# A change to a kernel

A Trainium2 kernel in raw Bass. Each change is traced through the code before it is run; then its result is given, and at the end why.

## The inputs

From the reference program:

~~~python
kernel_name = 'mk_flamingo_gated_d2_seqx_r2_f53e9f'
~~~

The reference program's inputs, by name, type and shape:

~~~text
x: float32 [8, 512, 512]
ctx_1024: float32 [8, 120, 512]
mask_BxS2_ik0: int32 [8, 120]
g_xattn: float32 [2]
g_ffn: float32 [2]
L0_xattn_W_q: float32 [512, 512]
L0_xattn_W_k: float32 [512, 512]
L0_xattn_W_v: float32 [512, 512]
L0_xattn_W_o: float32 [512, 512]
L0_ffn_Wc: float32 [512, 32, 4]
L0_ffn_bc: float32 [32, 4]
L0_ffn_W1: float32 [32, 4, 512, 32]
L0_ffn_b1: float32 [32, 4, 32]
L0_ffn_W2: float32 [32, 4, 512, 32]
L0_ffn_b2: float32 [32, 4, 512]
L1_xattn_Wq: float32 [512, 512]
L1_xattn_bq: float32 [512]
L1_xattn_Wk: float32 [512, 512]
L1_xattn_bk: float32 [512]
L1_xattn_Wv: float32 [512, 512]
L1_xattn_bv: float32 [512]
L1_xattn_Wo: float32 [512, 512]
L1_xattn_bo: float32 [512]
L1_ffn_W_r: float32 [512, 512]
L1_ffn_W_k: float32 [512, 512]
L1_ffn_W_v: float32 [512, 512]
L1_ffn_mu_r: float32 [512]
L1_ffn_mu_k: float32 [512]
~~~

## The kernel

This version passes the check below. Parts that the changes do not touch are left out, as marked.

~~~python
from contextlib import ExitStack
import concourse.bass as bass
import numpy as np
from concourse import mybir
ALU = mybir.AluOpType
ACT = mybir.ActivationFunctionType
AX = mybir.AxisListType
F32 = mybir.dt.float32
F32R = mybir.dt.float32r
I32 = mybir.dt.int32
P = 128
B, T, D = 8, 512, 512
S2 = 120
H, DK = 16, 32
C = D // P
NT = T // P
HJ = P // DK
ES, EF, G = 128, 32, 32
NG = B * T // G
GB = T // G
GT = P // G
NTILE = B * NT
EJ = P // EF
EK = ES // EJ
# ... lines 25 to 29 left out
def f(ap):
    return ap.bitcast(F32)
LN_STEPS = 4
class Steps:
    def __init__(self, eng, sem, base=0):
        self.eng, self.sem, self.base, self.n = eng, sem, base, 0
    def count(self, ins):
        ins.then_inc(self.sem, 1)
        self.n += 1
    def link(self, ins):
        self.count(ins)
        self.eng.wait_ge(self.sem, self.base + self.n)
def tools(nc, ctx):
    def sb(name, shape, dt=F32):
        return ctx.enter_context(nc.sbuf_tensor(name, shape, dt))
    def banks(*names):
        return {n: ctx.enter_context(nc.psum_tensor(n, [P, 512], F32)) for n in names}
    sems = []
    def sem(name):
        sems.append(nc.alloc_semaphore(name=name))
        return sems[-1]
    def clear():
        nc.clear_and_free_semaphores(sems)
        nc.all_engine_barrier()
    ctx.callback(clear)
    return sb, banks, sem
# ... lines 56 to 62 left out
        last = pe.matmul(out, al, bh, start=False, stop=(c == C - 1))
    return last
def keys_and_values(nc, ctx_t, weights, biases, mask, mask_t, x, kh_d, kl_d, v_d, xn_d):
    N = B * S2
    HALF = N // 2
    with ExitStack() as ctx:
        sb, banks, sem = tools(nc, ctx)
        raw = sb("kv_raw", [P, 4, C, D])
# ... lines 71 to 84 left out
        ps = banks("kv_p0", "kv_p1", "kv_p2", "kv_p3")
        NB = 4
        full = [sem(f"kv_full{i}") for i in range(NB)]
# ... lines 88 to 94 left out
        x_in, x_st = [sem(f"kv_x_in{i}") for i in range(2)], [sem(f"kv_x_st{i}") for i in range(2)]
        const, ve_done, rstd_done, xn_done = (sem("kv_" + s) for s in ("const", "ve_done", "rstd_done", "xn_done"))
        chain, pchain = sem("kv_chain"), sem("kv_pchain")
        bank = [ps[f"kv_p{i}"] for i in range(NB)]
# ... lines 99 to 309 left out
            def _(pe):
                for n, (lay, kind, u) in enumerate(units):
                    i = 2 * lay + (kind == "v")
                    if n:
                        pe.wait_ge(lo_done, C * (i + 2))
                    if n >= NB:
                        was, of, k = units[n - NB]
                        read_out = v_done if of == "v" else k_raw if was else k_lo
                        pe.wait_ge(read_out, k + 1 + (8 if of == "v" and was else 0))
                    if kind == "k":
                        m, half = u // 2, u % 2
                        cols = slice(half * HALF, (half + 1) * HALF)
                        last = three_passes(
                            pe, bank[n % NB][:, 0:HALF],
                            lambda c: (wh[:, i, c, m * P:(m + 1) * P], wl[:, i, c, m * P:(m + 1) * P]),
                            lambda c: (ch[:, c, cols], cl[:, c, cols]),
                            None if n else lambda c: pe.wait_ge(lo_done, C + c + 1))
                    else:
                        cols = slice(u * S2, (u + 1) * S2)
                        last = three_passes(pe, bank[n % NB][0:S2, :],
                                            lambda c: (ch[:, c, cols], cl[:, c, cols]),
                                            lambda c: (wh[:, i, c, :], wl[:, i, c, :]))
                    last.then_inc(full[n % NB], 1)
class Uses:
    def __init__(self, before, turn, last, after=(), first=None):
        self.before, self.turn, self.last, self.after = before, turn, last, after
        self.first = turn if first is None else first
# ... lines 337 to 349 left out
def attention(nc, lay, io):
    route, merge = lay == 0, lay == 1
    if route:
        S = Uses(["max"] * C + ["score"], ["score"] * 3 + ["bc"] + ["max"] * C + ["score"], ["score"] * 3 + ["bc"])
# ... lines 354 to 358 left out
    else:
        S = Uses(["ln1"] + ["max"] * C + ["score"], ["score"] * 3 + ["ln1", "bc"] + ["max"] * C + ["score"],
# ... lines 361 to 365 left out
    XS = 3 if merge else 2
    TQ = T // 4
    WV = (("w", W), ("v", V))
    TW = (("t", TB), ("w", W))
    with ExitStack() as ctx:
        sb, banks, sem = tools(nc, ctx)
# ... lines 372 to 377 left out
        xn = sb(n_("xn"), [P, NT, D])
# ... lines 379 to 389 left out
        part = sb(n_("part"), [P, 1])
# ... lines 391 to 402 left out
            chosen = sb(n_("chosen"), [P, NT, ES])
# ... lines 404 to 409 left out
            rp = sb(n_("rp"), [ES, NT, GT, D])
# ... lines 411 to 413 left out
        ps = banks(*(n_("b" + b) for b in names))
        bank = {k: ps[n_("b" + k)] for k in names}
        full, free = {k: sem(n_("full_" + k)) for k in names}, {k: sem(n_("free_" + k)) for k in names}
        x_in, x_st = sem(n_("x_in")), sem(n_("x_st"))
# ... lines 418 to 436 left out
        def turns(eng, turn, last=1):
# ... lines 438 to 444 left out
        with nc.Block() as block:
# ... lines 446 to 625 left out
                def turn(i):
                    last = last_turn(i)
                    if route and not first_turn(i):
                        power(i - 1)
                    if merge and not last:
                        power(i + 1)
                        add_bias(i + 1)
                    for g in range(C):
                        pool.wait_ge(a_hi, C * i + g + 1)
                        pool.tensor_tensor(atl[:, g], pvs[:, g], f(ath[:, g]), ALU.subtract).then_inc(a_lo, 1)
                    if merge and not last:
                        pool.wait_ge(full["m"], M.n(i, "sum", 0) + 1)
                        weigh_sums(i + 1)
# ... lines 639 to 642 left out
            def _(act):
# ... lines 644 to 648 left out
                def first_norm(i, cs):
                    for c in cs:
                        k, use = turned(i, c)
                        act.wait_ge(full[k], use + 1)
                        act.activation(xth[:, c], bank[k][:, :], ACT.Copy).then_inc(xt_hi, 1)
                def second_norm(i, cs):
                    for c in cs:
                        k, uses = TW[c % 2]
                        act.wait_ge(full[k], uses.n(i, "ln2", c // 2) + 1)
                        act.activation(ath[:, c], bank[k][:, :], ACT.Copy).then_inc(yt_hi, 1)
                def queries(i, ms):
                    for m in ms:
                        k, uses = WV[m % 2]
# ... lines 662 to 673 left out
                def high_parts(i):
                    hi, raw = ((wqh, raw_q), (woh, raw_o))[i]
# ... lines 676 to 747 left out
            def _(dve):
                steps = Steps(dve, dchain)
                def low_parts(i):
                    hi, lo, raw = ((wqh, wql, raw_q), (woh, wol, raw_o))[i]
# ... lines 752 to 757 left out
                def variance(steps, count, ins):
                    steps.link(ins)
                    steps.count(dve.memset(mark[:, NT:NT + 1], 0.0))
                    for t in range(NT):
                        ins = dve.bn_aggr(mv[:, t, :], stats[:, t, :])
# ... lines 763 to 773 left out
                def merged(steps, i, j, t):
                    k, uses = TW[t % 2]
# ... lines 776 to 794 left out
                def queries(j, ms):
                    for m in ms:
                        k = WV[m % 2][0]
                        dve.wait_ge(q_hi, C * j + m + 1)
                        src, dst = bank[k][:, :], ql[:, m]
                        if merge:
                            ins = dve.scalar_tensor_tensor(out=dst, in0=src, scalar=bq[:, m:m + 1], in1=f(qh[:, m]),
                                                           op0=ALU.add, op1=ALU.subtract)
                        else:
                            ins = dve.tensor_tensor(dst, src, f(qh[:, m]), ALU.subtract)
# ... lines 805 to 815 left out
                if merge:
# ... lines 817 to 819 left out
                    for t in range(NT):
                        ins = merged(steps, None, 0, t)
# ... lines 822 to 858 left out
                def turn(i):
# ... lines 860 to 871 left out
                    elif not last:
                        for t in range(NT):
                            ins = merged(steps, i, j, t)
# ... lines 875 to 897 left out
                    for t in range(NT):
                        k, uses = WV[t % 2]
# ... lines 900 to 907 left out
                        if route:
                            dve.wait_ge(free[k], uses.n(i, "o", t // 2) + 1)
                            ins = statistics(steps, xs[:, i % XS], t)
# ... lines 911 to 922 left out
            def _(pe):
                def first_norm(i, cs):
# ... lines 925 to 928 left out
                    for c in cs:
                        if merge:
                            k, use = f"s{c}", S.n(i, "ln1", 0)
                        else:
                            k, uses = TW[c % 2]
                            use = uses.n(i, "ln1", c // 2)
                        pe.wait_ge(free[k], use)
# ... lines 936 to 939 left out
                def second_norm(i, cs):
                    pe.wait_ge(normed, NT * i)
                    for c in cs:
                        k, uses = TW[c % 2]
                        pe.wait_ge(free[k], uses.n(i, "ln2", c // 2))
# ... lines 945 to 948 left out
                def first_ready(i):
                    def ready(c):
                        k, use = (f"s{c}", S.n(i, "ln1", 0)) if merge else \
                            (TW[c % 2][0], TW[c % 2][1].n(i, "ln1", c // 2))
                        pe.wait_ge(free[k], use + 1)
# ... lines 954 to 956 left out
                def queries(i, m):
                    k, uses = WV[m % 2]
                    pe.wait_ge(free[k], uses.n(i, "q", m // 2))
                    cols = slice(m * P, (m + 1) * P)
# ... lines 961 to 978 left out
                def scores(i, j, g):
                    use = S.n(i, "score", g - 1)
                    if g == 0:
                        pe.wait_ge(k_in, 16 * (j + 1))
                        for k, uses in WV:
                            pe.wait_ge(free[k], uses.n(i, "q", 1) + 1)
                    for b in range(HJ):
                        pe.wait_ge(free[f"s{b}"], use)
                    for n, rhs in enumerate((qh[:, g], ql[:, g], qh[:, g], mt[:, :])):
                        if g == 0 and n == 3:
                            pe.wait_ge(free["t"], TB.n(i, "mt", 0) + 1)
                        for b in range(HJ):
                            at = slice(b * DK, (b + 1) * DK)
                            lhs = kbd[at, g, b * S2:(b + 1) * S2] if n < 2 else (kl if n == 2 else mpick)[at, g, :]
                            ins = pe.matmul(bank[f"s{b}"][0:S2, :], lhs, rhs[at], start=(n == 0), stop=(n == 3))
                            if n == 3:
                                ins.then_inc(full[f"s{b}"], 1)
                def merge_tile(i, j, t):
                    k, uses = TW[t % 2]
                    if t == 0:
                        pe.wait_ge(permb_in, 16 * (j + 1))
                    pe.wait_ge(free[k], uses.n(i, "merge", t // 2))
                    out, cols = bank[k], slice(t * P, (t + 1) * P)
                    pe.matmul(out[:, :], permb[:, cols], b2h[:, :], start=True, stop=False, skip_group_check=True)
                    pe.matmul(out[:, :], permb[:, cols], b2l[:, :], start=False, stop=False, skip_group_check=True)
                    pe.wait_ge(rp_in[t], 16 * (j + 1))
                    for a in range(GT):
                        col = t * P + a * G
                        last = pe.matmul(out[a * G:(a + 1) * G, :], f(permb[:, col:col + G]), rp[:, t, a, :],
                                         start=False, stop=True, skip_group_check=True)
# ... lines 1009 to 1033 left out
                def choices(i):
                    pe.wait_ge(permed, i)
                    pe.wait_ge(free["t"], TB.n(i, "chosen", 0))
                    for t in range(NT):
                        last = pe.transpose(bank["t"][:, t * ES:(t + 1) * ES], perm[:, t * P:(t + 1) * P], ident[:, :])
                    last.then_inc(full["t"], 1)
                def turn(i):
                    last_, tail = last_turn(i), route and not first_turn(i)
                    merging = merge and not last_
                    def values(g):
                        for b in range(HJ):
                            pe.wait_ge(free[f"s{b}"], (S.n(i, "score", g - 1) if g else S.n(prior(i), "score", -1)) + 1)
                        if g == 0:
                            pe.wait_ge(free["m"], M.n(i, "sum", 0))
# ... lines 1048 to 1050 left out
                        for q in range(C):
                            for a in range(HJ):
                                ins = pe.matmul(bank["m"][a * DK:(a + 1) * DK, 0:TQ], sums[:, g, q, :],
                                                pr[:, (HJ * g + a) % RING, q * TQ:(q + 1) * TQ],
                                                start=(g == 0 and q == 0), stop=(g == C - 1 and q == C - 1),
                                                skip_group_check=True)
                        if g == C - 1:
                            ins.then_inc(full["m"], 1)
                        pe.wait_ge(free["v"], V.n(i, "pv", g))
                        for a in range(HJ):
                            h = HJ * g + a
                            ins = pe.matmul(bank["v"][a * DK:(a + 1) * DK, :], v[:, h * DK:(h + 1) * DK],
                                            pr[:, h % RING, :], start=True, stop=True)
                        ins.then_inc(full["v"], 1)
                    def spread(g):
                        k = f"s{g}"
                        pe.wait_ge(free[k], S.n(i, "bc", 0))
                        if g == 0:
                            pe.wait_ge(free["m"], M.n(i, "sum", 0) + 1)
                        for q in range(C):
                            ins = pe.matmul(bank[k][:, q * TQ:(q + 1) * TQ], bc[:, g, q, :], rx[:, :], start=True,
                                            stop=True)
                        ins.then_inc(full[k], 1)
# ... lines 1074 to 1076 left out
                    elif route and not last_:
# ... lines 1078 to 1083 left out
                    elif route and not last_:
# ... lines 1085 to 1101 left out
                    for g in range(C):
                        spread(g)
# ... lines 1104 to 1115 left out
                    for t in range(NT):
                        k, uses = WV[t % 2]
                        pe.wait_ge(free[k], uses.n(i, "o", t // 2))
                        out, cols = bank[k][:, :], slice(t * P, (t + 1) * P)
                        for m in range(C):
                            if t == 0:
                                pe.wait_ge(a_lo, C * i + m + 1)
                            pe.matmul(out, ath[:, m, cols], woh[:, m, :], start=(m == 0), stop=False)
                            pe.matmul(out, ath[:, m, cols], wol[:, m, :], start=False, stop=False)
                            ins = pe.matmul(out, atl[:, m, cols], woh[:, m, :], start=False, stop=(m == C - 1))
                            if m == C - 1:
                                ins.then_inc(full[k], 1)
                            if not last_:
                                if t < 2:
                                    max_tile(i, i + 1, 2 + t, m)
                                if t == NT - 1 and m == 0:
                                    max_rows(i)
                                if t == NT - 1 and m == 1:
                                    scores(i, i + 1, 0)
                turns(pe, turn)
                if route:
                    second_norm(B, range(C))
                    logits(B)
# ... lines 1139 to 1395 stand in the diff
        if c < 2:
            return 0 if i is None else i + 1
        return 0 if i is None else 3 * i + 1
    def out_use(i, t):
        return 3 * i + 1 + t // 2 + (0 if last_turn(i) else 1)
    last_turn = lambda i: isinstance(i, int) and i == B - 1
    with ExitStack() as ctx:
        sb, banks, sem = tools(nc, ctx)
        wh, wl = sb("f_wh", [P, 3, C, D], F32R), sb("f_wl", [P, 3, C, D], F32R)
        ident, mhalf = sb("f_ident", [P, P]), sb("f_mhalf", [P, NT])
        mu, gate = sb("f_mu", [P, 2, C]), sb("f_gate", [P, 1])
        x4 = sb("f_x4", [P, 4, NT, D])
        xn = sb("f_xn", [P, NT, D])
        stats, mv = sb("f_stats", [P, NT, 6]), sb("f_mv", [P, NT, 2])
        mark = sb("f_mark", [P, 1])
        ve, rstd = sb("f_ve", [P, NT]), sb("f_rstd", [P, NT])
        xt, dif = sb("f_xt", [P, C, T + 1]), sb("f_dif", [P, C, T])
        mix = sb("f_mix", [P, 2, 2, T])
        xm = [[sb(f"f_xm{a}{b}", [P, C, T], F32R) for b in "hl"] for a in "kr"]
        ka, kk = sb("f_ka", [P, 2, T]), sb("f_kk", [P, 2, T])
        kh, kl = sb("f_kh", [P, C, T], F32R), sb("f_kl", [P, C, T], F32R)
        th, tmp = sb("f_th", [P, NT, D]), sb("f_tmp", [P, 2, D])
        names = [f"f_{a}{b}" for a in "tkrv" for b in range(2)]
        bank = banks(*names)
        full, free = {k: sem(k + "_full") for k in names}, {k: sem(k + "_free") for k in names}
        w_in, c_in, x_in, x_st = [sem(f"f_w_in{i}") for i in range(3)], sem("f_c_in"), sem("f_x_in"), sem("f_x_st")
# ... lines 1422 to 1428 left out
        with nc.Block() as block:
            @block.sync
            def _(sp):
                def load_x(j):
                    sp.dma_start(x4[:, j % 4], io["x"][j].rearrange("(t p) d -> p t d", p=P)).then_inc(x_in, 16)
                load_x(0)
                for i in range(2):
                    sp.dma_start(mu[:, i, :], io["mu"][i]).then_inc(c_in, 16)
                sp.dma_start(gate[:, :], io["gate"].partition_broadcast(P)).then_inc(c_in, 16)
                for i in range(3):
                    sp.dma_start(raws[i], io["w"][i].rearrange("(c p) n -> p c n", p=P)).then_inc(w_in[i], 16)
                sp.wait_ge(x_in, 16)
                load_x(1)
                def turn(i):
                    if not isinstance(i, int):
                        sp.wait_ge(x_st, 16 * i)
                        sp.sem_inc(stored, 1)
                        sp.wait_ge(xn_done, NT * (i + 2))
                        load_x(i + 2)
                    sp.wait_ge(out_done, NT * (i + 1))
                    sp.dma_start(io["out"][i].rearrange("(t p) d -> p t d", p=P), x4[:, i % 4]).then_inc(x_st, 16)
                with sp.Fori(0, B - 2) as i:
                    turn(i)
                turn(B - 2)
                turn(B - 1)
                sp.wait_ge(x_st, 16 * B)
            @block.gpsimd
            def _(pool):
                steps = Steps(pool, fchain)
                steps.link(pool.memset(ident[:, :], 0.0))
                pool.affine_select(out=ident[:, :], in_=ident[:, :], compare_op=ALU.not_equal, fill=1.0, base=0,
                                   pattern=[[-1, P]], channel_multiplier=1)
                steps.link(pool.memset(mhalf[:, :], -0.5))
                pool.memset(xt[:, :, 0:1], 0.0)
                pool.drain().then_inc(const, 1)
                def power(j):
                    pool.wait_ge(ve_done, j + 1)
                    pool.tensor_tensor(rstd[:, :], ve[:, :], mhalf[:, :], ALU.pow).then_inc(rstd_done, 1)
                def mixes(j, a):
                    for c in range(C):
                        pool.wait_ge(mix_hi[a], C * j + c + 1)
                        pool.tensor_tensor(xm[a][1][:, c], mix[:, a, c % 2], f(xm[a][0][:, c]), ALU.subtract)\
                            .then_inc(mix_lo[a], 1)
                power(0)
                mixes(0, 0)
                mixes(0, 1)
                def turn(i):
                    if not last_turn(i):
                        power(i + 1)
                    for m in range(C):
                        pool.wait_ge(free[f"f_k{m % 2}"], 2 * i + m // 2 + 1)
                        if m >= 2:
                            pool.wait_ge(k_lo, C * i + m - 1)
                        pool.tensor_tensor(kk[:, m % 2], ka[:, m % 2], ka[:, m % 2], ALU.mult).then_inc(squared, 1)
                    if not last_turn(i):
                        mixes(i + 1, 0)
                        mixes(i + 1, 1)
                with pool.Fori(0, B - 1) as i:
                    turn(i)
                turn(B - 1)
            @block.scalar
            def _(act):
                def high_parts(i):
                    act.wait_ge(w_in[i], 16)
                    for c in range(C):
                        act.activation(wh[:, i, c], raws[i][:, c], ACT.Copy).then_inc(w_hi, 1)
# ... lines 1495 to 1498 left out
                def transposed(i):
                    for c, k in enumerate(TURN_BANK):
                        act.wait_ge(full[k], turned(i, c) + 1)
                        act.activation(xt[:, c, 1:T + 1], bank[k][:, :], ACT.Copy).then_inc(free[k], 1)
                def mixes(j, a, chunks=range(C)):
                    for c in chunks:
                        act.wait_ge(mixed[a], C * j + c + 1)
                        act.activation(xm[a][0][:, c], mix[:, a, c % 2], ACT.Copy).then_inc(mix_hi[a], 1)
# ... lines 1507 to 1511 left out
                def turn(i):
                    def relu(m):
# ... lines 1514 to 1516 left out
                        act.activation(ka[:, m % 2], bank[f"f_k{m % 2}"][:, :], ACT.Relu)\
# ... lines 1518 to 1537 left out
                with act.Fori(0, B - 1) as i:
                    turn(i)
                turn(B - 1)
            @block.vector
            def _(dve):
                def low_parts(i):
                    for c in range(C):
                        dve.wait_ge(w_hi, C * i + c + 1)
                        dve.tensor_tensor(wl[:, i, c], raws[i][:, c], f(wh[:, i, c]), ALU.subtract).then_inc(w_lo, 1)
                dve.wait_ge(const, 1)
                steps = Steps(dve, dchain)
                dve.wait_ge(gated, 1)
                steps.link(dve.tensor_scalar(gate[:, :], gate[:, :], 0.5, None, ALU.mult))
                def norm(steps, x, j):
                    steps.count(dve.memset(mark[:, :], 0.0))
                    for t in range(NT):
                        ins = dve.bn_stats(stats[:, t, :], x[:, t, :])
                    steps.link(ins)
                    steps.count(dve.memset(mark[:, :], 0.0))
                    for t in range(NT):
                        ins = dve.bn_aggr(mv[:, t, :], stats[:, t, :])
                    steps.link(ins)
                    dve.tensor_scalar(ve[:, :], mv[:, :, 1], EPS, None, ALU.add).then_inc(ve_done, 1)
                    dve.wait_ge(rstd_done, j + 1)
                    for t in range(NT):
                        dve.tensor_scalar(xn[:, t, :], x[:, t, :], mv[:, t, 0:1], rstd[:, t:t + 1],
                                          ALU.subtract, ALU.mult).then_inc(xn_done, 1)
                def mixes(steps, i, j, a):
                    for c in range(C):
                        if a == 0:
                            dve.wait_ge(free[TURN_BANK[c]], turned(i, c) + 1)
                            steps.link(dve.tensor_tensor(dif[:, c], xt[:, c, 1:T + 1], xt[:, c, 0:T], ALU.subtract))
                        if c >= 2:
                            dve.wait_ge(mix_lo[a], C * j + c - 1)
                        dve.scalar_tensor_tensor(out=mix[:, a, c % 2], in0=dif[:, c], scalar=mu[:, a, c:c + 1],
                                                 in1=xt[:, c, 0:T], op0=ALU.mult, op1=ALU.add).then_inc(mixed[a], 1)
                dve.wait_ge(x_in, 16)
# ... lines 1575 to 1582 left out
                def turn(i):
                    steps = Steps(dve, dchain, BEFORE + TURN * i)
                    if not last_turn(i):
                        dve.wait_ge(x_in, 16 * (i + 2))
                        norm(steps, x4[:, (i + 1) % 4], i + 1)
                    for m in range(C):
                        dve.wait_ge(k_hi, C * i + m + 1)
                        dve.wait_ge(squared, C * i + m + 1)
                        dve.tensor_tensor(kl[:, m], kk[:, m % 2], f(kh[:, m]), ALU.subtract).then_inc(k_lo, 1)
                    if not last_turn(i):
                        mixes(steps, i, i + 1, 0)
                        for k in range(2):
                            dve.wait_ge(full[f"f_r{k}"], 2 * i + 2)
                        mixes(steps, i, i + 1, 1)
                    for t in range(NT):
                        dve.wait_ge(free[f"f_r{t % 2}"], 2 * i + t // 2 + 1)
                        dve.wait_ge(full[f"f_v{t % 2}"], out_use(i, t) + 1)
                        dve.scalar_tensor_tensor(out=tmp[:, t % 2], in0=th[:, t], scalar=1.0,
                                                 in1=bank[f"f_v{t % 2}"][:, :], op0=ALU.add, op1=ALU.mult)\
                           .then_inc(free[f"f_v{t % 2}"], 1)
                        dve.wait_ge(free[f"f_v{t % 2}"], out_use(i, t) + 1)
                        xt_ = x4[:, i % 4, t]
                        dve.scalar_tensor_tensor(out=xt_, in0=tmp[:, t % 2], scalar=gate[:, 0:1], in1=xt_,
                                                 op0=ALU.mult, op1=ALU.add).then_inc(out_done, 1)
# ... lines 1607 to 1611 left out
            def _(pe):
# ... lines 1613 to 1652 left out
def build(nc, a, out):
# ... lines 1654 to 1669 left out
    experts(nc, dict(chosen=chosen_d, xn=xn_d.rearrange("b (t p) d -> (b t) p d", p=P), w1=a["w1"], b1=a["b1"], w2=a["w2"],
                     rp=rp_d))
# ... lines 1672 to 1675 left out
def kernel(**inputs):
# ... lines 1677 to 1680 left out
    arrays = dict(
# ... lines 1682 to 1685 left out
        w1=g["L0_ffn_W1"].reshape(ES, D, EF).transpose(1, 0, 2).reshape(D, ES * EF),
        b1=g["L0_ffn_b1"].reshape(EK, P).T,
        w2=g["L0_ffn_W2"].reshape(ES, D, EF).transpose(0, 2, 1).reshape(ES * EF, D),
# ... lines 1689 to 1703 left out
~~~

## The check

Each version is built for the chip and then run in the instruction-level simulator with its race detector on. The run must end, and the outputs must be finite and agree with the reference within bounds. A version can fail by a data race, a semaphore race, a deadlock, NaN or inf, wrong values, a read of memory that it has not written, or a refusal by the build. The simulator fills memory that was never written with NaN and refuses most reads of bytes that still belong to an earlier tile.

## Change 1, to the kernel above

~~~diff
--- before.py
+++ after.py
@@ -1139,257 +1139,204 @@
                     choices(B)
 def experts(nc, io):
     XQ = NTILE // 4
-    NG4, NW = 4, 2
-    WG = EK // 4
-    with ExitStack() as outer:
-        inner = outer.enter_context(nc.sbuf_tensor("e_inner", [P, EK, NG], F32))
-        with ExitStack() as ctx:
-            sb, banks, sem = tools(nc, ctx)
-            bd = sb("e_bd", [P, NTILE, ES * GT], F32R)
-            gt = sb("e_gt", [P, ES, NG])
-            raw = sb("e_raw", [P, 2, XQ, P])
-            xh, xl = sb("e_xh", [P, NTILE, P], F32R), sb("e_xl", [P, NTILE, P], F32R)
-            w1 = sb("e_w1", [P, ES, EF])
-            b1 = sb("e_b1", [P, EK])
-            gmask = sb("e_gmask", [P, GT])
-            chosen = inner[:, :, :]
-            ON_POOL = [n for n in range(NTILE) if n % 3 == 2]
-            def spread(eng, n, done):
-                eng.tensor_tensor(bd[:, n].rearrange("p (e g) -> p e g", g=GT),
-                                  chosen[:, n].unsqueeze(2).broadcast_to([P, ES, GT]),
-                                  gmask[:, :].unsqueeze(1).broadcast_to([P, ES, GT]), ALU.mult).then_inc(done, 1)
-            names = [f"e_g{i}" for i in range(NG4)] + [f"e_h{i}" for i in range(NW)]
-            bank = banks(*names)
-            full, free = {k: sem(k + "_full") for k in names}, {k: sem(k + "_free") for k in names}
-            raw_in, w1_in, b1_in = [sem(f"e_raw_in{i}") for i in range(2)], sem("e_w1_in"), sem("e_b1_in")
-            chosen_in = [sem(f"e_chosen_in{i}") for i in range(4)]
-            chain, masked, bd_pool, bd_dve = sem("e_chain"), sem("e_masked"), sem("e_bd_pool"), sem("e_bd_dve")
-            x_hi, x_lo, init = sem("e_x_hi"), sem("e_x_lo"), sem("e_init")
-            GU, WU = NTILE // NG4, WG // NW
-            with nc.Block() as block:
-                @block.sync
-                def _(sp):
-                    def load_tokens(c, q):
-                        sp.dma_start(raw[:, q % 2], io["xn"][q * XQ:(q + 1) * XQ].rearrange("n p d -> p n d")[
-                            :, :, bass.ds(c * P, P)]).then_inc(raw_in[q % 2], 16)
-                    def load_choices(q):
-                        sp.dma_start(chosen[:, q * XQ:(q + 1) * XQ], io["chosen"][:, q * XQ:(q + 1) * XQ])\
-                          .then_inc(chosen_in[q], 16)
-                    def load_w1(c):
-                        sp.dma_start(w1[:, :, :], io["w1"][bass.ds(c * P, P), :].rearrange(
-                            "p (e f) -> p e f", f=EF)).then_inc(w1_in, 16)
-                    load_tokens(0, 0)
-                    load_choices(0)
-                    load_tokens(0, 1)
-                    for q in range(1, 4):
-                        load_choices(q)
-                    sp.dma_start(b1[:, :], io["b1"]).then_inc(b1_in, 16)
-                    for q in range(2, 4):
-                        sp.wait_ge(x_lo, q - 1)
-                        load_tokens(0, q)
-                    load_w1(0)
-                    with sp.Fori(0, C - 1) as c:
-                        for q in range(4):
-                            sp.wait_ge(x_lo, 4 * c + q + 3)
-                            load_tokens(c + 1, q)
-                        for w in range(NW):
-                            sp.wait_ge(full[f"e_h{w}"], WU * (c + 1))
-                        load_w1(c + 1)
-                @block.scalar
-                def _(act):
-                    def turn(c, tiles):
-                        for g in range(NG4):
-                            act.wait_ge(full[f"e_g{g}"], GU * c)
-                        for q in range(4):
-                            act.wait_ge(raw_in[q % 2], 16 * (2 * c + q // 2 + 1))
-                            act.activation(xh[:, q * XQ:(q + 1) * XQ], raw[:, q % 2], ACT.Copy).then_inc(x_hi, 1)
-                            if isinstance(c, int):
-                                gathered(c, [n for n in tiles if q and n // XQ == q - 1])
-                        if isinstance(c, int):
-                            gathered(c, [n for n in tiles if n // XQ == 3])
-                        else:
-                            for w in range(NW):
-                                act.wait_ge(full[f"e_h{w}"], WU * c)
-                            gathered(c, tiles)
-                    def gathered(c, tiles):
-                        for n in tiles:
-                            k = n % NG4
-                            act.wait_ge(full[f"e_g{k}"], GU * c + n // NG4 + 1)
-                            act.activation(gt[:, :, n * GT:(n + 1) * GT],
-                                           bank[f"e_g{k}"][:, :].rearrange("p (e g) -> p e g", g=GT), ACT.Copy)\
-                               .then_inc(free[f"e_g{k}"], 1)
-                    turn(0, range(NTILE))
-                    with act.Fori(1, C) as c:
-                        turn(c, range(0, NTILE, 2))
-                @block.gpsimd
-                def _(pool):
-                    steps = Steps(pool, chain)
-                    steps.link(pool.memset(gmask[:, :], 0.0))
-                    for a in range(GT):
-                        steps.link(pool.memset(gmask[a * G:(a + 1) * G, a:a + 1], 1.0))
-                    pool.drain().then_inc(masked, 1)
-                    def low_part(c, q):
-                        pool.wait_ge(x_hi, 4 * c + q + 1)
-                        pool.tensor_tensor(xl[:, q * XQ:(q + 1) * XQ], raw[:, q % 2],
-                                           f(xh[:, q * XQ:(q + 1) * XQ]), ALU.subtract).then_inc(x_lo, 1)
-                    for q in range(4):
-                        low_part(0, q)
-                        pool.wait_ge(chosen_in[q], 16)
-                        for n in range(q * XQ, (q + 1) * XQ):
-                            if n in ON_POOL:
-                                spread(pool, n, bd_pool)
-                    with pool.Fori(1, C) as c:
-                        for q in range(4):
-                            low_part(c, q)
-                @block.vector
-                def _(dve):
-                    dve.wait_ge(masked, 1)
-                    for n in range(NTILE):
-                        if n % XQ == 0:
-                            dve.wait_ge(chosen_in[n // XQ], 16)
-                        if n not in ON_POOL:
-                            spread(dve, n, bd_dve)
-                    dve.wait_ge(b1_in, 16)
-                    dve.wait_ge(bd_dve, NTILE - len(ON_POOL))
-                    dve.wait_ge(bd_pool, len(ON_POOL))
-                    dve.tensor_copy(inner[:, :, :], b1[:, :].unsqueeze(2).broadcast_to([P, EK, NG])).then_inc(init, 1)
-                    dve.wait_ge(init, 1)
-                    def turn(c, tiles):
-                        for w in range(NW):
-                            dve.wait_ge(full[f"e_h{w}"], WU * c)
-                        for n in tiles:
-                            k = n % NG4
-                            dve.wait_ge(full[f"e_g{k}"], GU * c + n // NG4 + 1)
-                            dve.tensor_copy(gt[:, :, n * GT:(n + 1) * GT],
-                                            bank[f"e_g{k}"][:, :].rearrange("p (e g) -> p e g", g=GT))\
-                               .then_inc(free[f"e_g{k}"], 1)
-                        for w in range(WG):
-                            k = w % NW
-                            dve.wait_ge(full[f"e_h{k}"], WU * c + w // NW + 1)
-                            part = inner[:, 4 * w:4 * w + 4, :]
-                            dve.tensor_tensor(part, bank[f"e_h{k}"][:, :].rearrange("p (k n) -> p k n", n=NG), part,
-                                              ALU.add).then_inc(free[f"e_h{k}"], 1)
-                    turn(0, ())
-                    with dve.Fori(1, C) as c:
-                        turn(c, range(1, NTILE, 2))
-                @block.tensor
-                def _(pe):
-                    with pe.Fori(0, C) as c:
-                        for n in range(NTILE):
-                            k = n % NG4
-                            if n % XQ == 0:
-                                pe.wait_ge(x_lo, 4 * c + n // XQ + 1)
-                            if n in ON_POOL:
-                                pe.wait_ge(bd_pool, ON_POOL.index(n) + 1)
-                            else:
-                                pe.wait_ge(bd_dve, n + 1 - sum(m < n for m in ON_POOL))
-                            pe.wait_ge(free[f"e_g{k}"], GU * c + n // NG4)
-                            pe.matmul(bank[f"e_g{k}"][:, :], xh[:, n, :], bd[:, n, :], start=True, stop=False)
-                            pe.matmul(bank[f"e_g{k}"][:, :], xl[:, n, :], bd[:, n, :], start=False, stop=True)\
-                              .then_inc(full[f"e_g{k}"], 1)
-                        pe.wait_ge(w1_in, 16 * (c + 1))
-                        for k in range(NG4):
-                            pe.wait_ge(free[f"e_g{k}"], GU * (c + 1))
-                        for w in range(WG):
-                            k = w % NW
-                            pe.wait_ge(free[f"e_h{k}"], WU * c + w // NW)
-                            for b in range(4):
-                                for a in range(EJ):
-                                    e = (4 * w + b) * EJ + a
-                                    ins = pe.matmul(bank[f"e_h{k}"][a * EF:(a + 1) * EF, b * NG:(b + 1) * NG],
-                                                    w1[:, e, :], gt[:, e, :], start=True, stop=True,
-                                                    skip_group_check=True)
-                            ins.then_inc(full[f"e_h{k}"], 1)
-        with ExitStack() as ctx:
-            sb, banks, sem = tools(nc, ctx)
-            diag = sb("o_diag", [P, 2, 4, EJ, NG])
-            w2 = sb("o_w2", [P, 2, 4, D])
-            out = sb("o_out", [NG, 4, EJ, D])
-            names = [f"o_p{i}" for i in range(8)]
-            bank = banks(*names)
-            full, free = [sem(k + "_full") for k in names], [sem(k + "_free") for k in names]
-            w2_in, out_st = [sem(f"o_w2_in{i}") for i in range(2)], [sem(f"o_out_st{i}") for i in range(4)]
-            zero, diag_done = sem("o_zero"), sem("o_diag_done")
-            NE = 16
-            TURNS = WG // 2
-            with nc.Block() as block:
-                @block.sync
-                def _(sp):
-                    def load(g, s, first):
-                        if not first:
-                            for k in range(8):
-                                sp.wait_ge(full[k], 4 * (g // 2) + 2 * s)
-                        sp.dma_start(w2[:, s], io["w2"].rearrange("(k p) d -> p k d", p=P)[:, bass.ds(g * 4, 4)])\
-                          .then_inc(w2_in[s], 16)
-                    for s in range(2):
-                        sp.dma_start(w2[:, s], io["w2"].rearrange("(k p) d -> p k d", p=P)[:, s * 4:s * 4 + 4])\
-                          .then_inc(w2_in[s], 16)
-                    def turn(u, last):
-                        for s in range(2):
-                            for q in range(4):
-                                for k in range(4):
-                                    sp.wait_ge(free[(4 * q + k) % 8], 4 * u + 2 * s + q // 2 + 1)
-                                sp.dma_start(io["rp"][:, bass.ds(u * 2 * NE + s * NE + 4 * q, 4), :], out[:, q])\
-                                  .then_inc(out_st[q], 16)
-                            if not last:
-                                for k in range(8):
-                                    sp.wait_ge(full[k], 4 * u + 2 * s + 2)
-                                sp.dma_start(w2[:, s], io["w2"].rearrange("(k p) d -> p k d", p=P)[
-                                    :, bass.ds(u * 8 + 8 + s * 4, 4)]).then_inc(w2_in[s], 16)
-                    with sp.Fori(0, TURNS - 1) as u:
-                        turn(u, False)
-                    turn(TURNS - 1, True)
-                    for q in range(4):
-                        sp.wait_ge(out_st[q], 16 * WG)
-                def read_out(eng, copy, u, s, parity):
-                    for e in range(parity, NE, 2):
-                        k, q = e % 8, e // 4
-                        eng.wait_ge(full[k], 4 * u + 2 * s + e // 8 + 1)
-                        if e % 4 == parity:
-                            eng.wait_ge(out_st[q], 16 * (2 * u + s))
-                        copy(out[:, q, e % 4], bank[names[k]][:, :]).then_inc(free[k], 1)
-                @block.gpsimd
-                def _(pool):
-                    pool.memset(diag[:, :, :, :, :], 0.0).then_inc(zero, 1)
-                @block.scalar
-                def _(act):
-                    with act.Fori(0, TURNS) as u:
-                        for s in range(2):
-                            read_out(act, lambda o, x: act.activation(o, x, ACT.Copy), u, s, 0)
-                @block.vector
-                def _(dve):
-                    dve.wait_ge(zero, 1)
-                    def spread(u, s):
+    WG, WE = EK // 4, 4 * EJ
+    SETS, TS = NTILE // 4, 4
+    RB, RO, KS, RW = 6, 6, 8, 6
+    EARLY = 2
+    with ExitStack() as ctx:
+        sb, banks, sem = tools(nc, ctx)
+        inner = sb("e_inner", [P, EK, NG])
+        gt = [sb(f"e_gt{i}", [P, ES, NG]) for i in range(2)]
+        xc = sb("e_xc", [P, 2, NTILE, P])
+        w1, b1 = sb("e_w1", [P, RW, WE, EF]), sb("e_b1", [P, EK])
+        chosen = sb("e_chosen", [P, NTILE, ES])
+        out = gt[0][:, :, :].rearrange("p e n -> p (e n)")[:, 0:RO * EJ * D].rearrange("p (q e d) -> p q e d", q=RO, e=EJ)
+        w2 = xc[:, :, :, :].rearrange("p s n d -> p s (n d)").rearrange("p s (k d) -> p s k d", d=D)
+        gnames, hnames = [f"e_g{i}" for i in range(RB)], [f"e_h{i}" for i in range(2)]
+        ps = banks(*gnames, *hnames)
+        gbank, hbank = [ps[k] for k in gnames], [ps[k] for k in hnames]
+        g_full, g_free = [sem(f"e_g_full{i}") for i in range(RB)], [sem(f"e_g_free{i}") for i in range(RB)]
+        h_full, h_free = [sem(f"e_h_full{i}") for i in range(2)], [sem(f"e_h_free{i}") for i in range(2)]
+        x_in = [[sem(f"e_x_in{i}{q}") for q in range(4)] for i in range(2)]
+        chosen_in, w1_in, b1_in = [sem(f"e_chosen_in{q}") for q in range(4)], [sem(f"e_w1_in{w}") for w in range(RW)], \
+            sem("e_b1_in")
+        relued = sem("e_relued")
+        w2_in, out_st = [sem(f"e_w2_in{i}") for i in range(2)], [sem(f"e_out_st{i}") for i in range(RO)]
+        def use(n, a):
+            u = 4 * n + a
+            return u % RB, u // RB
+        def uses(b, n):
+            return len(range(b, 4 * n, RB))
+        def on_act(s, a):
+            return a < 2 or (a == 2 and s % 2 == 0)
+        def first_result(k):
+            return SETS * C + k
+        with nc.Block() as block:
+            @block.sync
+            def _(sp):
+                def load_tokens(c, q):
+                    sp.dma_start(xc[:, c % 2, q * XQ:(q + 1) * XQ], io["xn"][q * XQ:(q + 1) * XQ].rearrange(
+                        "n p d -> p n d")[:, :, c * P:(c + 1) * P]).then_inc(x_in[c % 2][q], 16)
+                def load_choices(q):
+                    sp.dma_start(chosen[:, q * XQ:(q + 1) * XQ], io["chosen"][:, q * XQ:(q + 1) * XQ])\
+                      .then_inc(chosen_in[q], 16)
+                def load_w1(r):
+                    c, w = r // WG, r % WG
+                    sp.dma_start(w1[:, r % RW], io["w1"][c * P:(c + 1) * P, w * WE * EF:(w + 1) * WE * EF].rearrange(
+                        "p (e f) -> p e f", f=EF)).then_inc(w1_in[r % RW], 16)
+                def load_w2(g):
+                    sp.dma_start(w2[:, g % 2], io["w2"].rearrange("(k p) d -> p k d", p=P)[:, g * KS:(g + 1) * KS])\
+                      .then_inc(w2_in[g % 2], 16)
+                for q in range(4):
+                    load_tokens(0, q)
+                    load_choices(q)
+                sp.dma_start(b1[:, :], io["b1"]).then_inc(b1_in, 16)
+                for w in range(RW):
+                    load_w1(w)
+                for q in range(4):
+                    load_tokens(1, q)
+                for c in range(C):
+                    for s in range(SETS):
+                        for a in range(4):
+                            b, n = use(SETS * c + s, a)
+                            sp.wait_ge(g_full[b], n + 1)
+                        if s % 2 and c + 2 < C:
+                            load_tokens(c + 2, s // 2)
+                        if s == SETS - 1 and c + 2 >= C:
+                            load_w2(c + 2 - C)
+                        if c:
+                            sp.wait_ge(h_full[s % 2], (SETS * (c - 1) + s) // 2 + 1)
+                            load_w1(WG * (c - 1) + s + RW)
+                for s in range(WG - RW):
+                    sp.wait_ge(h_full[s % 2], (SETS * (C - 1) + s) // 2 + 1)
+                    load_w1(WG * (C - 1) + s + RW)
+                for k in range(EK):
+                    for a in range(EJ):
+                        b, n = use(first_result(k), a)
+                        sp.wait_ge(g_free[b], n + 1)
+                    sp.dma_start(io["rp"][:, EJ * k:EJ * (k + 1), :], out[:, k % RO]).then_inc(out_st[k % RO], 16)
+                    if k % KS == KS - 1 and k // KS + 2 < EK // KS:
+                        load_w2(k // KS + 2)
+                for q in range(RO):
+                    sp.wait_ge(out_st[q], 16 * len(range(q, EK, RO)))
+            def gathered(c, s, a):
+                b, _ = use(SETS * c + s, a)
+                return gt[c % 2][:, :, :].rearrange("p e (t g) -> p g e t", g=GT)[:, a, :, TS * s:TS * (s + 1)], \
+                    gbank[b][:, :].rearrange("p (t e) -> p e t", t=TS)
+            @block.scalar
+            def _(act):
+                def results(k):
+                    if k >= RO:
+                        act.wait_ge(out_st[k % RO], 16 * (k // RO))
+                    for a in (0, 1):
+                        b, n = use(first_result(k), a)
+                        act.wait_ge(g_full[b], n + 1)
+                        act.activation(out[:, k % RO, a], gbank[b][:, :], ACT.Copy).then_inc(g_free[b], 1)
+                for c in range(C):
+                    for s in range(SETS):
+                        for a in range(4):
+                            if on_act(s, a):
+                                b, n = use(SETS * c + s, a)
+                                act.wait_ge(g_full[b], n + 1)
+                                dst, src = gathered(c, s, a)
+                                act.activation(dst, src, ACT.Copy).then_inc(g_free[b], 1)
+                for w in range(WG):
+                    part = inner[:, 4 * w:4 * w + 4, :]
+                    act.wait_ge(h_free[w % 2], (WG * (C - 1) + w) // 2 + 1)
+                    act.activation(part, part, ACT.Relu).then_inc(relued, 1)
+                    if w >= EARLY:
+                        results(w - EARLY)
+                for k in range(WG - EARLY, EK):
+                    results(k)
+            @block.vector
+            def _(dve):
+                def results(k):
+                    if k >= RO:
+                        dve.wait_ge(out_st[k % RO], 16 * (k // RO))
+                    for a in (2, 3):
+                        b, n = use(first_result(k), a)
+                        dve.wait_ge(g_full[b], n + 1)
+                        dve.tensor_copy(out[:, k % RO, a], gbank[b][:, :]).then_inc(g_free[b], 1)
+                def add(c, w):
+                    part = inner[:, 4 * w:4 * w + 4, :]
+                    dve.wait_ge(h_full[w % 2], (WG * c + w) // 2 + 1)
+                    src = hbank[w % 2][:, :].rearrange("p (k n) -> p k n", n=NG)
+                    if c == 0:
+                        before = b1[:, 4 * w:4 * w + 4].unsqueeze(2).broadcast_to([P, 4, NG])
+                        if w == 0:
+                            dve.wait_ge(b1_in, 16)
+                    else:
+                        before = part
+                    dve.tensor_tensor(part, src, before, ALU.add).then_inc(h_free[w % 2], 1)
+                for c in range(C + 1):
+                    for s in range(SETS):
+                        for a in range(4):
+                            if c < C and not on_act(s, a):
+                                b, n = use(SETS * c + s, a)
+                                dve.wait_ge(g_full[b], n + 1)
+                                dst, src = gathered(c, s, a)
+                                dve.tensor_copy(dst, src).then_inc(g_free[b], 1)
+                        if c:
+                            add(c - 1, s)
+                        if c == C and s >= EARLY:
+                            results(s - EARLY)
+                for k in range(WG - EARLY, EK):
+                    results(k)
+            @block.tensor
+            def _(pe):
+                def gather(c, s):
+                    if c == 0 and s % 2 == 0:
+                        pe.wait_ge(chosen_in[s // 2], 16)
+                    if s % 2 == 0:
+                        pe.wait_ge(x_in[c % 2][s // 2], 16 * (c // 2 + 1))
+                    for a in range(4):
+                        b, n = use(SETS * c + s, a)
+                        pe.wait_ge(g_free[b], n)
+                    for t in range(TS):
+                        for a in range(4):
+                            rows = slice(a * G, (a + 1) * G)
+                            b, _ = use(SETS * c + s, a)
+                            ins = pe.matmul(gbank[b][:, t * ES:(t + 1) * ES], xc[rows, c % 2, TS * s + t, :],
+                                            chosen[rows, TS * s + t, :], start=True, stop=True)
+                            if t == TS - 1:
+                                ins.then_inc(g_full[b], 1)
+                def hidden(c, w):
+                    if w == 0:
+                        for b in range(RB):
+                            pe.wait_ge(g_free[b], uses(b, SETS * (c + 1)))
+                    r = WG * c + w
+                    pe.wait_ge(w1_in[r % RW], 16 * (r // RW + 1))
+                    pe.wait_ge(h_free[w % 2], (WG * c + w) // 2)
+                    for b in range(4):
                         for a in range(EJ):
-                            rows = slice(a * EF, (a + 1) * EF)
-                            dve.tensor_scalar(diag[rows, s, :, a, :], inner[rows, bass.ds(u * 8 + s * 4, 4), :], 0.0,
-                                              None, ALU.max).then_inc(diag_done, 1)
-                    spread(0, 0)
-                    def turn(u, last):
-                        for s in range(2):
-                            if s == 0:
-                                for k in range(8):
-                                    dve.wait_ge(full[k], 4 * u)
-                                spread(u, 1)
-                            elif not last:
-                                for k in range(8):
-                                    dve.wait_ge(full[k], 4 * u + 2)
-                                spread(u + 1, 0)
-                            read_out(dve, dve.tensor_copy, u, s, 1)
-                    with dve.Fori(0, TURNS - 1) as u:
-                        turn(u, False)
-                    turn(TURNS - 1, True)
-                @block.tensor
-                def _(pe):
-                    with pe.Fori(0, TURNS) as u:
-                        for s in range(2):
-                            pe.wait_ge(diag_done, EJ * (2 * u + s + 1))
-                            pe.wait_ge(w2_in[s], 16 * (u + 1))
-                            for e in range(NE):
-                                k = e % 8
-                                pe.wait_ge(free[k], 4 * u + 2 * s + e // 8)
-                                pe.matmul(bank[names[k]][:, :], diag[:, s, e // EJ, e % EJ, :], w2[:, s, e // EJ, :],
-                                          start=True, stop=True).then_inc(full[k], 1)
+                            e = (4 * w + b) * EJ + a
+                            ins = pe.matmul(hbank[w % 2][a * EF:(a + 1) * EF, b * NG:(b + 1) * NG],
+                                            w1[:, r % RW, b * EJ + a, :], gt[c % 2][:, e, :], start=True, stop=True,
+                                            skip_group_check=True)
+                    ins.then_inc(h_full[w % 2], 1)
+                def results(k):
+                    if k % 4 == 0:
+                        pe.wait_ge(relued, k // 4 + 1)
+                    if k % KS == 0:
+                        pe.wait_ge(w2_in[k // KS % 2], 16 * (k // KS // 2 + 1))
+                    for a in range(EJ):
+                        b, n = use(first_result(k), a)
+                        pe.wait_ge(g_free[b], n)
+                    for a in range(EJ):
+                        rows = slice(a * EF, (a + 1) * EF)
+                        b, _ = use(first_result(k), a)
+                        pe.matmul(gbank[b][:, :], inner[rows, k, :], w2[rows, k // KS % 2, k % KS, :], start=True,
+                                  stop=True).then_inc(g_full[b], 1)
+                for c in range(C + 1):
+                    for s in range(SETS):
+                        if c < C:
+                            gather(c, s)
+                        if c:
+                            hidden(c - 1, s)
+                        if c == C and s >= EARLY:
+                            results(s - EARLY)
+                for k in range(WG - EARLY, EK):
+                    results(k)
 def feed_forward(nc, io):
     TURN_BANK = ("f_t0", "f_t1", "f_v0", "f_v1")
     def turned(i, c):
~~~

### Trace

1. Hunk list. One hunk replaces `experts`.
   - Two phases and two blocks become one; GpSimd, `bd`, `gmask`, `xh`/`xl`, `diag` and all `Fori` go.
   - New SBUF: `inner`, `gt[0..1]`, `xc`, six-slot `w1`, `b1`, `chosen`; `out` is a view of `gt[0]`, `w2` a view of `xc`.
   - PSUM: six `gbank`, two `hbank`. Semaphores: `g_full/g_free`, `h_full/h_free`, `x_in`, `chosen_in`, `w1_in`, `b1_in`, `relued`, `w2_in`, `out_st`.
   - SP, Activation, Vector and Tensor programs are rewritten.

2. Constants: C=4, NTILE=32, XQ=8, ES=128, EK=32, EJ=4, WG=8, WE=16, SETS=8, TS=4.
   Space in bytes per partition: inner 16384, gt 2*65536=131072, xc 32768, w1 6*16*32*4=12288, b1 128, chosen 16384. The total is 209024. The Trainium skill's SBUF page gives about 208 KiB usable, so about 3,800 remain. The old first phase summed to 204944. Eight 2 KiB banks fill PSUM exactly, as `o_p0..7` did. It fits.

3. View shapes. `out` takes 6*4*512=12288 of the 16384 elements of `gt[0]`. `w2` splits each 32*128=4096 slot of `xc` into 8 by 512, which equals KS by D. Both fit.

4. Is the gather the same sum? Old: mask `gmask[a*G:(a+1)*G, a]` and column `n*GT+a`. New: `xc[rows]` times `chosen[rows]` with rows a*32..a*32+31, and the destination view `"p e (t g) -> p g e t"` at `a`, tile `TS*s+t`, which is column 4*tile+a. The bank holds `(t e)` and is read as `p e t`, shape [128,128,4] on both sides. Each matmul has K=32, M=128, N=128, plain fp32, start and stop both true; four column blocks of one bank never accumulate. The values agree.

5. Do row tiles meet in one bank? For set 0 the banks are 0,1,2,3; set 1: 4,5,0,1; set 2: 2,3,4,5. Within a set the four `a` have distinct banks. Bank 0 passes from u=0 (a=0) to u=6 (a=2), after `pe.wait_ge(g_free[b], n)` with n=1. Every earlier matmul of that bank was read out by then, so no two row tiles share a bank at once.

6. Who increments `g_free`? Activation for a<2 and for a=2 on even sets, Vector otherwise; in the result stage a 0,1 and 2,3. Each use has one reader. Use n+1 of a bank starts only after PE saw n, so two increments are never open together on one bank. `hidden(c,0)` comes after `gather(c+1,0)` and waits `uses(b, SETS*(c+1))`: for c=0, b=0 this is len(range(0,32,6))=6, b=2 is 5. These are exactly the c uses, and any later increment follows them by PE's own wait.

7. `gt` reuse. Could `gather(2,0)` results overwrite `gt[0]` while `hidden(0,·)` reads? PE order is gather(1,7), hidden(0,7), gather(2,0). The copies wait `g_full` of gather(2,0); the Trainium skill's TensorE page says matmuls complete in program order, so hidden(0,7) is finished. The same holds for c=3 and `gt[1]`. 

8. `out` inside `gt[0]`. First writes come from `results(0)`, after `g_full` of its matmuls, issued after hidden(3,2). The last reader of `gt[0]` is hidden(2,7), earlier on PE; hidden(3,·) reads `gt[1]`. The earlier writers of `gt[0]` were waited by hidden(2,0). No conflict remains.

9. `xc` and `w2`. `load_tokens(c + 2, s // 2)` at odd s follows `g_full` of sets 2q and 2q+1, which are the readers of that quarter. Waits are 16 for c=0,1 and 32 for c=2,3 on `x_in[c%2][q]`, one load at a time. `load_w2(0)` fires after all sets of c=2 (slot 0), `load_w2(1)` after c=3 (slot 1). At k=7 `load_w2(2)` follows `g_free` of results(7), so PE's reads of group 0 are over; k=15 loads group 3. PE waits 16,16,32,32. Counts match.

10. `w1` ring. Loads 0..5 come first; after hidden(c-1,s), r=8(c-1)+s, load r+6 takes the same slot r%6. The loop reaches 16+7+6=29, the tail adds 30 and 31. PE waits `16*(r//RW+1)`: r=6 gives 32, r=31 gives 96. The DMA slice is 16*32=512 columns, and `b*EJ+a` with e=16w+4b+a selects the right expert. 

11. `hbank` and `inner`. Uses of parity w%2 before (c,w) number (8c+w)//2, which is PE's wait on `h_free`; Vector waits one more on `h_full`. Is add(1,w) reading `part` without a wait on add(0,w)? hidden(1,0) waits `h_free[0]` at 4, which includes add(0,0), and add(1,0) waits that matmul's `h_full`; w=7 gives 7 against add(0,7) at 4. Ordered through PE. `before` for c=0 is `b1` broadcast after `b1_in`; the PSUM operand is single.

12. Relu. `h_free[w % 2]` at (24+w)//2+1 is 13 for w=0,1 and 16 for w=6,7, exactly add(3,w). PE waits `relued` k//4+1, so k=4 needs 2 and k=31 needs 8. `inner[rows,k,:]` against `w2[rows,…,k%KS,:]` pairs the a*32+f rows as `(k p)` does, and slots 4k+a go to `rp[:, 4k:4k+4]`.

13. Is there a cycle in the tail? PE at s=2: hidden(3,2), then results(0), needing relu 0, which needs add(3,0); nothing later. Activation relus w=2 before results(0), needing hidden(3,2), already issued ahead. At s=4, results(2) needs banks freed by results(0) and results(1); Activation reaches results(1) after relu 3, from hidden(3,3), also ahead. hidden(3,6) needs load 30, which SP issues after hidden(3,0) alone. results(6) waits `out_st[0]`≥16, from the k=0 store, whose `g_free` waits come from both readers. It drains.

14. Middle stretch: PE at c=2, s=3 needs copies of earlier sets; Vector may sit in add(1,2), which needs hidden(1,2), issued before. SP at (2,3) needs `h_full` of hidden(1,3), whose weights r=11 were issued after hidden(0,5). It advances.

15. End. SP waits stores: slots 0,1 reach 96, the others 80. All input DMAs were waited by PE or Vector before the semaphores clear. The removed `masked`, `bd_*`, `diag_done` waits guarded buffers that are gone or, ahead of the old copy into `inner`, the reads of `chosen` as a view of `inner`; `chosen` now has its own tensor.

16. Weighing. No fault was found. The riskiest access is `out` written over `gt[0]`, closed by `act.wait_ge(g_full[b], n + 1)` behind hidden(2,7) in PE order. The residual risks are the about 3,800 spare bytes and fp32 matmuls on 32-row tiles, on which no printed builder rule objects. The forecast is that the version passes.

Verdict before the run: it passes the check (chance of passing: 86 in 100).

### Result

The version passed the check. It also gave the right result on a Trainium2 chip.

## Why change 1 passed

A near version deadlocked:

~~~text
DeadlockException: Deadlock detected!
simulate(): machine quiescent with 17 timeline(s) still parked — deadlock:
  core 0 I-4809: parked on SemWait { wait: SyncWait { sync_type: semaphore, id: 106, ant_name: Some("e_g_free0"), wait_mode: sem_ge_imm, wait_value: Some(25), wait_reg: None }, receive_overhead_ns: 0 }
  core 0 I-5146: parked on SemWait { wait: SyncWait { sync_type: semaphore, id: 114, ant_name: Some("e_h_free0"), wait_mode: sem_ge_imm, wait_value: Some(16), wait_reg: None }, receive_overhead_ns: 8 }
[cut]
~~~

From that version to this one:

~~~diff
--- before.py
+++ after.py
@@ -1208,4 +1208,7 @@
                             sp.wait_ge(h_full[s % 2], (SETS * (c - 1) + s) // 2 + 1)
                             load_w1(WG * (c - 1) + s + RW)
+                for s in range(WG - RW):
+                    sp.wait_ge(h_full[s % 2], (SETS * (C - 1) + s) // 2 + 1)
+                    load_w1(WG * (C - 1) + s + RW)
                 for k in range(EK):
                     for a in range(EJ):
~~~

The weak point is the last two loads into the six-slot `w1` ring. Inside the `c` loop, `load_w1(WG * (c - 1) + s + RW)` issues r=6..13, 14..21 and 22..29 for c=1, 2, 3. The tail `for s in range(WG - RW):` adds 30 and 31.

`hidden(3, 6)` has r=30, slot 0, and needs `w1_in[0]` at 16*(30//6+1)=96. Without the tail only r=0, 6, 12, 18, 24 land there, giving 80, so PE can never pass. That follows from the code; the PE line falls in the cut part.

The message fits. `e_h_free0` at 16 is Activation's `act.wait_ge(h_free[w % 2], ...)` for w=6, (24+6)//2+1; likely I-5146. `e_g_free0` at 25 is likely SP's `g_free` wait for k=4, a=0 (use 144 = 6*24), whose `results(4)` PE issues only after `hidden(3, 6)`.

The tail also protects the overwrite: its wait of 13 on `h_full[0]` and `h_full[1]` covers `hidden(3, 0)` and `hidden(3, 1)`, the last readers of slots 0 and 1 before it (r=24, 25). Matmuls complete in program order by the Trainium skill's TensorE page, so earlier readers are done too.

The trace in hindsight. Step 10 decided it: "The loop reaches 16+7+6=29, the tail adds 30 and 31", against PE's need of 96 for r=30 and 31. Step 13 placed load 30 after `hidden(3,0)` alone; the code also puts it ahead of the stores, which is what keeps SP from waiting on results that need it. The run settles both doubts of step 16: the build accepts the kernel with the about 3,800 spare bytes of step 2, and the fp32 matmuls on 32-row tiles pass both the simulator and the chip.

To carry over. When a prefetching ring replaces a reload loop, list every load index issued and compare each slot's total increments with the consumer's last wait, including the final loads that fall past the main loop (here WG - RW = 2). Also check that those last loads are issued before the producer waits on anything the consumer does after them.
